# A change to a kernel

A Trainium2 kernel in Tile for eight cores. Each change is traced through the code before it is run; then its result is given, and at the end why.

## The inputs

From the reference program:

~~~python
kernel_name = 'mk_macaron_d1_jaxref_r8_69a1c3'
~~~

The reference program's inputs, by name, type and shape, before any split over the cores:

~~~text
L0_attn_x: bfloat16 [4, 1024, 128]
L0_attn_Wq: bfloat16 [128, 128]
L0_attn_bq: bfloat16 [128]
L0_attn_Wk: bfloat16 [128, 128]
L0_attn_bk: bfloat16 [128]
L0_attn_Wv: bfloat16 [128, 128]
L0_attn_bv: bfloat16 [128]
L0_attn_Wq2: bfloat16 [128, 128]
L0_attn_bq2: bfloat16 [128]
L0_attn_Wk2: bfloat16 [128, 128]
L0_attn_bk2: bfloat16 [128]
L0_attn_Wv2: bfloat16 [128, 128]
L0_attn_bv2: bfloat16 [128]
L0_attn_Wo: bfloat16 [128, 128]
L0_attn_bo: bfloat16 [128]
L0_attn_gamma: bfloat16 [128]
L0_attn_beta: bfloat16 [128]
L0_ffn_gate_w: bfloat16 [8, 128]
L0_ffn_w1: bfloat16 [8, 128, 512]
L0_ffn_b1: bfloat16 [8, 512]
L0_ffn_w2: bfloat16 [8, 512, 128]
L0_ffn_b2: bfloat16 [8, 128]
~~~

## The kernel

This version passes the check below.

~~~python
import concourse.bass as bass
import concourse.tile as tile
from concourse import mybir
from concourse.masks import make_identity
FP32 = mybir.dt.float32
BF16 = mybir.dt.bfloat16
ALU = mybir.AluOpType
ACTF = mybir.ActivationFunctionType
AX = mybir.AxisListType
def input_shard_spec():
    return {"L0_attn_x": (("core_a", "core_b"), "hbm", None)}
def kernel(tc, ins, outs):
    nc = tc.nc
    out = outs[0]
    pid = nc.partition_id()
    ALLC = [list(range(8))]
    with (
        tc.sbuf_pool(name="const", bufs=1) as cp,
        tc.sbuf_pool(name="work", bufs=2) as wp,
        tc.sbuf_pool(name="hid", bufs=3) as hp,
        tc.psum_pool(name="ph", bufs=4) as ph,
        tc.psum_pool(name="po", bufs=2) as po,
        tc.psum_pool(name="pt", bufs=2) as pt,
    ):
        nc.scalar.preload_act_table_set("natural_log_exp_and_others")
        x_sb = cp.tile([128, 4, 128], BF16, name="x_sb")
        nc.sync.dma_start(
            out=x_sb[:],
            in_=ins["L0_attn_x"][:, :, :].rearrange("b (p j) h -> p (b j) h", p=128),
        )
        g_sb = cp.tile([8, 128], BF16, name="g_sb")
        nc.sync.dma_start(out=g_sb[:], in_=ins["L0_ffn_gate_w"][:, :])
        w1_sb = cp.tile([128, 8, 512], BF16, name="w1_sb")
        w2_sb = cp.tile([128, 8, 4, 128], BF16, name="w2_sb")
        b1_sb = cp.tile([128, 8, 4], BF16, name="b1_sb")
        b2_sb = cp.tile([8, 128], BF16, name="b2_sb")
        w1v = ins["L0_ffn_w1"][:, :, :].rearrange("e h f -> h e f")
        w2v = ins["L0_ffn_w2"][:, :, :].rearrange("e (p c) h -> p e c h", c=4)
        nc.gpsimd.dma_start(
            out=b1_sb[:], in_=ins["L0_ffn_b1"][:, :].rearrange("e (p c) -> p e c", c=4)
        )
        for q in range(4):
            s = slice(2 * q, 2 * q + 2)
            nc.sync.dma_start(out=w1_sb[:, s, :], in_=w1v[:, s, :])
            nc.sync.dma_start(out=w2_sb[:, s, :, :], in_=w2v[:, s, :, :])
        nc.gpsimd.dma_start(out=b2_sb[:], in_=ins["L0_ffn_b2"][:, :])
        wa = {}
        for n in ("Wq", "Wk", "Wv", "Wq2", "Wk2", "Wv2", "Wo"):
            wa[n] = cp.tile([128, 128], BF16, name="a_" + n)
            nc.gpsimd.dma_start(out=wa[n][:], in_=ins["L0_attn_" + n][:, :])
        rows = cp.tile([1, 6, 128], BF16, name="rows")
        for i, n in enumerate(("bq", "bk", "bv", "bq2", "bk2", "bv2")):
            nc.gpsimd.dma_start(out=rows[:, i, :], in_=ins["L0_attn_" + n][:].unsqueeze(0))
        bcs = {}
        for n in ("bo", "gamma", "beta"):
            bcs[n] = cp.tile([128, 128], BF16, name="bc_" + n)
            nc.gpsimd.dma_start(
                out=bcs[n][:], in_=ins["L0_attn_" + n][:].partition_broadcast(128)
            )
        ident = cp.tile([128, 128], BF16, name="ident")
        make_identity(nc, ident[:])
        ones_row = cp.tile([1, 128], BF16, name="ones_row")
        nc.vector.memset(ones_row[:], 1.0)
        bmask = cp.tile([128, 16, 8], FP32, name="bmask")
        nc.gpsimd.memset(bmask[:], 1.0)
        nc.gpsimd.affine_select(
            out=bmask[:], in_=bmask[:], pattern=[[-8, 16], [0, 8]],
            compare_op=ALU.is_ge, fill=0.0, base=0, channel_multiplier=1,
        )
        nc.gpsimd.affine_select(
            out=bmask[:], in_=bmask[:], pattern=[[8, 16], [0, 8]],
            compare_op=ALU.is_ge, fill=0.0, base=7, channel_multiplier=-1,
        )
        epst = {}
        for i, v in enumerate((1e-5, 1e-3)):
            epst[v] = cp.tile([128, 1], FP32, name="eps%d" % i)
            nc.gpsimd.memset(epst[v][:], v)
        gT = cp.tile([128, 8], BF16, name="gT")
        pg = pt.tile([128, 8], BF16, name="pg", tag="t")
        nc.tensor.transpose(pg[:], g_sb[:], ident[:8, :8])
        nc.vector.tensor_copy(gT[:], pg[:])
        b1f = cp.tile([128, 8, 4], FP32, name="b1f")
        nc.vector.tensor_copy(b1f[:], b1_sb[:])
        wf = cp.tile([128, 3, 128], BF16, name="wf")
        bf = cp.tile([1, 3, 128], BF16, name="bfr")
        for i, n in enumerate(("q", "k", "v")):
            pw = pt.tile([128, 128], BF16, name="pw", tag="t")
            nc.tensor.transpose(pw[:], wa["W" + n][:], ident[:])
            wT = wp.tile([128, 128], BF16, name="wT")
            nc.scalar.copy(wT[:], pw[:])
            pw2 = pt.tile([128, 128], FP32, name="pw2", tag="t")
            nc.tensor.matmul(pw2[:], lhsT=wT[:], rhs=wa["W" + n + "2"][:], start=True, stop=True)
            nc.scalar.copy(wf[:, i, :], pw2[:])
            pb = pt.tile([128, 1], FP32, name="pb", tag="t")
            nc.tensor.matmul(pb[:], lhsT=rows[:, i, :], rhs=ones_row[:, :1], start=True, stop=True)
            bcol = wp.tile([128, 1], BF16, name="bcol")
            nc.vector.tensor_copy(bcol[:], pb[:])
            pb2 = pt.tile([1, 128], FP32, name="pb2", tag="t")
            nc.tensor.matmul(pb2[:], lhsT=bcol[:], rhs=wa["W" + n + "2"][:], start=True, stop=True)
            nc.vector.tensor_add(bf[:, i, :], pb2[:], rows[:, 3 + i, :])
        def ln_stats(src, eps, name):
            st = wp.tile([128, 4, 6], FP32, name="st_" + name)
            mv = wp.tile([128, 4, 2], FP32, name="mv_" + name)
            rs = wp.tile([128, 4], FP32, name="rs_" + name)
            for j in range(4):
                nc.vector.bn_stats(out=st[:, j, :], in_=src[:, j, :])
            for j in range(4):
                nc.vector.bn_aggr(out=mv[:, j, :], in_=st[:, j, :])
            nc.scalar.activation(rs[:], mv[:, :, 1], ACTF.Ln, bias=epst[eps][:])
            nc.scalar.activation(rs[:], rs[:], ACTF.Exp, scale=-0.5)
            return mv, rs
        def norm_T(src, name):
            mv, rs = ln_stats(src, 1e-5, name)
            xn = wp.tile([128, 4, 128], BF16, name="xn")
            xnT = wp.tile([128, 512], BF16, name="xnT")
            pT = pt.tile([128, 512], BF16, name="pT", tag="t")
            for j in range(4):
                nc.vector.tensor_scalar(
                    out=xn[:, j, :], in0=src[:, j, :], scalar1=mv[:, j, 0:1],
                    scalar2=rs[:, j : j + 1], op0=ALU.subtract, op1=ALU.mult,
                )
                nc.tensor.transpose(pT[:, 128 * j : 128 * j + 128], xn[:, j, :], ident[:])
            nc.scalar.copy(xnT[:], pT[:])
            return xn, xnT
        def ffn(src, name):
            xn, xnT = norm_T(src, name)
            lg = pt.tile([128, 4, 8], FP32, name="lg", tag="t")
            for j in range(4):
                nc.tensor.matmul(lg[:, j, :], lhsT=xnT[:, 128 * j : 128 * j + 128], rhs=gT[:], start=True, stop=True)
            lgs = wp.tile([128, 4, 8], FP32, name="lgs")
            nc.vector.tensor_copy(lgs[:], lg[:])
            mx = wp.tile([128, 4, 8], FP32, name="mx")
            for j in range(4):
                nc.vector.max(out=mx[:, j, :], in_=lgs[:, j, :])
            ex = wp.tile([128, 4, 8], FP32, name="ex")
            nc.vector.tensor_tensor(out=ex[:], in0=lgs[:], in1=mx[:, :, 0:1].to_broadcast([128, 4, 8]), op=ALU.subtract)
            nc.scalar.activation(ex[:], ex[:], ACTF.Exp)
            msk = wp.tile([128, 4, 8], FP32, name="msk")
            nc.vector.tensor_tensor(out=msk[:], in0=lgs[:], in1=mx[:, :, 1:2].to_broadcast([128, 4, 8]), op=ALU.is_ge)
            zs = wp.tile([128, 4], FP32, name="zs")
            nc.vector.reduce_sum(zs[:], ex[:], axis=AX.X)
            rz = wp.tile([128, 4], FP32, name="rz")
            nc.vector.reciprocal(rz[:], zs[:])
            wg = wp.tile([128, 4, 8], FP32, name="wg")
            nc.vector.scalar_tensor_tensor(out=wg[:], in0=ex[:], scalar=0.5, in1=msk[:], op0=ALU.mult, op1=ALU.mult)
            nc.vector.tensor_tensor(out=wg[:], in0=wg[:], in1=rz[:].unsqueeze(2).to_broadcast([128, 4, 8]), op=ALU.mult)
            wgb = wp.tile([128, 4, 8], BF16, name="wgb")
            nc.vector.tensor_copy(wgb[:], wg[:])
            pwT = pt.tile([8, 512], BF16, name="pwT", tag="t")
            for j in range(4):
                nc.tensor.transpose(pwT[:, 128 * j : 128 * j + 128], wgb[:, j, :], ident[:])
            wgT = wp.tile([8, 512], BF16, name="wgT")
            nc.vector.tensor_copy(wgT[:], pwT[:])
            pb2 = pt.tile([128, 4, 128], FP32, name="pbb", tag="t")
            for j in range(4):
                nc.tensor.matmul(pb2[:, j, :], lhsT=wgT[:, 128 * j : 128 * j + 128], rhs=b2_sb[:], start=True, stop=True)
            acc = cp.tile([128, 4, 128], FP32, name="acc_" + name)
            nc.vector.tensor_tensor(out=acc[:], in0=pb2[:], in1=src[:], op=ALU.add)
            hts = [None] * 8
            def up(e):
                hT = hp.tile([128, 4, 512], BF16, name="hT")
                hts[e] = hT
                for c in range(4):
                    p = ph.tile([128, 512], FP32, name="p_h")
                    nc.tensor.matmul(p[:], lhsT=w1_sb[:, e, c::4], rhs=xnT[:], start=True, stop=True)
                    if (c % 4) == 3:
                        nc.vector.tensor_scalar(
                            out=hT[:, c, :], in0=p[:], scalar1=b1f[:, e, c : c + 1], scalar2=0.0,
                            op0=ALU.add, op1=ALU.max,
                        )
                    else:
                        nc.scalar.activation(hT[:, c, :], p[:], ACTF.Relu, bias=b1f[:, e, c : c + 1])
            def down(e):
                hT = hts[e]
                p = po.tile([128, 4, 128], FP32, name="p_o")
                for j in range(4):
                    for c in range(4):
                        nc.tensor.matmul(
                            p[:, j, :], lhsT=hT[:, c, 128 * j : 128 * j + 128], rhs=w2_sb[:, e, c, :],
                            start=(c == 0), stop=(c == 3),
                        )
                for j in range(4):
                    nc.vector.scalar_tensor_tensor(
                        out=acc[:, j, :], in0=p[:, j, :], scalar=wg[:, j, e : e + 1], in1=acc[:, j, :],
                        op0=ALU.mult, op1=ALU.add,
                    )
            up(0)
            for e in range(8):
                if e < 7:
                    up(e + 1)
                down(e)
            return acc
        x1 = ffn(x_sb, "f1")
        xn, xnT = norm_T(x1, "at")
        qk = cp.tile([128, 4, 256], BF16, name="qk")
        vt = cp.tile([128, 4, 128], FP32, name="vt")
        for j in range(4):
            p = ph.tile([128, 384], FP32, name="p_qkv", tag="p_h")
            nc.tensor.matmul(p[:], lhsT=xnT[:, 128 * j : 128 * j + 128], rhs=wf[:].rearrange("p a b -> p (a b)"), start=True, stop=False)
            nc.tensor.matmul(p[:], lhsT=ones_row[:], rhs=bf[:].rearrange("p a b -> p (a b)"), start=False, stop=True)
            e1 = wp.tile([128, 256], BF16, name="e1")
            nc.scalar.activation(e1[:], p[:, :256], ACTF.Exp)
            nc.vector.tensor_scalar_min(e1[:], e1[:], 1.0)
            nc.vector.scalar_tensor_tensor(out=qk[:, j, :], in0=p[:, :256], scalar=0.0, in1=e1[:], op0=ALU.max, op1=ALU.add)
            nc.scalar.copy(vt[:, j, :], p[:, 256:])
        pS = pt.tile([128, 128], FP32, name="pS", tag="t")
        for j in range(4):
            nc.tensor.matmul(pS[:], lhsT=qk[:, j, :128], rhs=qk[:, j, 128:], start=(j == 0), stop=(j == 3))
        ST = cp.tile([128, 128], BF16, name="ST")
        nc.vector.tensor_tensor(out=ST[:], in0=pS[:], in1=bmask[:].rearrange("p a b -> p (a b)"), op=ALU.mult)
        pM = pt.tile([128, 128], FP32, name="pM", tag="t")
        nc.tensor.matmul(pM[:], lhsT=ST[:], rhs=wa["Wo"][:], start=True, stop=True)
        Mo = cp.tile([128, 128], BF16, name="Mo")
        nc.vector.tensor_copy(Mo[:], pM[:])
        Mall = cp.tile([128, 8, 128], BF16, name="Mall")
        with tc.collective(replica_groups=ALLC, shared_outs=[Mall[:]], sems=1) as cc:
            (rs_,) = cc.sems
            inc = cc.remote_dma_broadcast_einops(Mall[:], Mo[:], remote_sem=rs_, repeat="R p f -> S p R f")
            cc.wait_inc(rs_, inc, acquire=[Mall[:]])
        prod = cp.tile([128, 4, 128], FP32, name="prod")
        nc.vector.tensor_tensor(out=prod[:], in0=qk[:, :, :128], in1=qk[:, :, 128:], op=ALU.mult)
        qs = cp.tile([128, 64], FP32, name="qs")
        nc.vector.reduce_sum(qs[:], prod[:].rearrange("p j (h d) -> p (j h) d", d=8), axis=AX.X)
        nc.vector.tensor_scalar_add(qs[:], qs[:], 1e-6)
        nc.vector.reciprocal(qs[:], qs[:])
        vb = cp.tile([128, 4, 128], BF16, name="vb")
        nc.vector.tensor_tensor(
            out=vb[:].rearrange("p j (h d) -> p (j h) d", d=8),
            in0=vt[:].rearrange("p j (h d) -> p (j h) d", d=8),
            in1=qs[:].unsqueeze(2).to_broadcast([128, 64, 8]), op=ALU.mult,
        )
        pv = pt.tile([128, 512], BF16, name="pv", tag="t")
        for j in range(4):
            nc.tensor.transpose(pv[:, 128 * j : 128 * j + 128], vb[:, j, :], ident[:])
        vT = cp.tile([128, 512], BF16, name="vT")
        nc.scalar.copy(vT[:], pv[:])
        xb = cp.tile([128, 4, 128], FP32, name="xb")
        nc.gpsimd.tensor_tensor(out=xb[:], in0=xn[:], in1=bcs["bo"][:].unsqueeze(1).to_broadcast([128, 4, 128]), op=ALU.add)
        x1b = cp.tile([128, 4, 128], FP32, name="x1b")
        nc.gpsimd.tensor_tensor(out=x1b[:], in0=x1[:], in1=bcs["beta"][:].unsqueeze(1).to_broadcast([128, 4, 128]), op=ALU.add)
        base = (pid // 2) * 2
        y = cp.tile([128, 4, 128], FP32, name="y")
        py = po.tile([128, 4, 128], FP32, name="py", tag="p_o")
        Mp = cp.tile([128, 2, 128], BF16, name="Mp")
        nc.vector.tensor_copy(Mp[:], Mall[:, bass.ds(base, 2), :])
        for j in range(4):
            for i in range(2):
                nc.tensor.matmul(py[:, j, :], lhsT=vT[:, 128 * j : 128 * j + 128], rhs=Mp[:, i, :], start=(i == 0), stop=(i == 1))
        nc.vector.tensor_tensor(out=y[:], in0=py[:], in1=xb[:], op=ALU.add)
        mv, rs = ln_stats(y, 1e-3, "ln3")
        x2 = cp.tile([128, 4, 128], FP32, name="x2")
        for j in range(4):
            nc.vector.tensor_scalar(
                out=x2[:, j, :], in0=y[:, j, :], scalar1=mv[:, j, 0:1], scalar2=rs[:, j : j + 1],
                op0=ALU.subtract, op1=ALU.mult,
            )
        nc.vector.tensor_tensor(out=x2[:], in0=x2[:], in1=bcs["gamma"][:].unsqueeze(1).to_broadcast([128, 4, 128]), op=ALU.mult)
        nc.vector.tensor_tensor(out=x2[:], in0=x2[:], in1=x1b[:], op=ALU.add)
        x3 = ffn(x2, "f2")
        ob = cp.tile([128, 4, 128], BF16, name="ob")
        nc.vector.tensor_copy(ob[:], x3[:])
        oall = cp.tile([128, 8, 512], BF16, name="oall")
        with tc.collective(replica_groups=ALLC, shared_outs=[oall[:]], sems=1) as cc:
            (rs_,) = cc.sems
            inc = cc.remote_dma_broadcast_einops(
                oall[:], ob[:].rearrange("p j h -> p (j h)"), remote_sem=rs_, repeat="R p f -> S p R f"
            )
            cc.wait_inc(rs_, inc, acquire=[oall[:]])
        nc.sync.dma_start(
            out=out[:, :, :].flatten().rearrange("(r p f) -> p r f", r=8, p=128), in_=oall[:]
        )
~~~

## The check

Each version is built for the chip and then run in the instruction-level simulator with its race detector on. The run must end, and the outputs must be finite and agree with the reference within bounds. A version can fail by a data race, a semaphore race, a deadlock, NaN or inf, wrong values, a read of memory that it has not written, or a refusal by the build. The simulator fills memory that was never written with NaN and refuses most reads of bytes that still belong to an earlier tile. Tile gives a tile its slot at its first write; tiles of one tag take their slots in the order in which the code first writes them, while other ready work may be reordered; a deadlock over slots is found when the kernel is built. The race detector takes semaphore waits and drains, with what follows from them, as order. Queue order serves between TensorE's matmuls and transposes, except in the row-tile case below; on another engine it does not order a compute instruction's write after an earlier compute instruction's read, whatever the distance. It also counts as data races, when nothing orders them, two engines on one PSUM bank and 32-partition quadrant, reads included; two matmuls from different row tiles of one tiling mode into one bank and quadrant; and two Pool instructions in which different Q7 cores both read or both write the same 16 partitions, the cores being counted from each operand's start partition. A wait on an engine's compute instruction covers its earlier compute instructions. Most reads of SBUF or PSUM bytes last written under another tensor's name are refused, padding included.

## Change 1, to the kernel above

~~~diff
--- before.py
+++ after.py
@@ -8,60 +8,88 @@
 ACTF = mybir.ActivationFunctionType
 AX = mybir.AxisListType
 def input_shard_spec():
-    return {"L0_attn_x": (("core_a", "core_b"), "hbm", None)}
+    return {"L0_attn_x": (None, ("core_a", "core_b", "hbm"), None)}
 def kernel(tc, ins, outs):
     nc = tc.nc
     out = outs[0]
-    pid = nc.partition_id()
     ALLC = [list(range(8))]
+    NT = 4
+    NE = 8
     with (
         tc.sbuf_pool(name="const", bufs=1) as cp,
-        tc.sbuf_pool(name="work", bufs=2) as wp,
-        tc.sbuf_pool(name="hid", bufs=3) as hp,
-        tc.psum_pool(name="ph", bufs=4) as ph,
+        tc.sbuf_pool(name="work", bufs=3) as wp,
+        tc.sbuf_pool(name="hid", bufs=5) as hp,
+        tc.psum_pool(name="ph", bufs=3) as ph,
         tc.psum_pool(name="po", bufs=2) as po,
-        tc.psum_pool(name="pt", bufs=2) as pt,
+        tc.psum_pool(name="pt", bufs=3) as pt,
     ):
         nc.scalar.preload_act_table_set("natural_log_exp_and_others")
-        x_sb = cp.tile([128, 4, 128], BF16, name="x_sb")
-        nc.sync.dma_start(
-            out=x_sb[:],
-            in_=ins["L0_attn_x"][:, :, :].rearrange("b (p j) h -> p (b j) h", p=128),
-        )
+        x_sb = cp.tile([128, NT, 128], BF16, name="x_sb")
+        xv = ins["L0_attn_x"][:, :, :].rearrange("b p h -> p b h")
+        nc.sync.dma_start(out=x_sb[:, 0, :], in_=xv[:, 0, :])
+        w1_sb = cp.tile([128, NE, 512], BF16, name="w1_sb")
+        w1p = cp.tile([128, NE, 512], BF16, name="w1p")
+        w2_sb = cp.tile([128, NE, 4, 128], BF16, name="w2_sb")
+        b2_sb = cp.tile([8, 128], BF16, name="b2_sb")
         g_sb = cp.tile([8, 128], BF16, name="g_sb")
-        nc.sync.dma_start(out=g_sb[:], in_=ins["L0_ffn_gate_w"][:, :])
-        w1_sb = cp.tile([128, 8, 512], BF16, name="w1_sb")
-        w2_sb = cp.tile([128, 8, 4, 128], BF16, name="w2_sb")
-        b1_sb = cp.tile([128, 8, 4], BF16, name="b1_sb")
-        b2_sb = cp.tile([8, 128], BF16, name="b2_sb")
         w1v = ins["L0_ffn_w1"][:, :, :].rearrange("e h f -> h e f")
         w2v = ins["L0_ffn_w2"][:, :, :].rearrange("e (p c) h -> p e c h", c=4)
-        nc.gpsimd.dma_start(
-            out=b1_sb[:], in_=ins["L0_ffn_b1"][:, :].rearrange("e (p c) -> p e c", c=4)
-        )
-        for q in range(4):
+        nc.sync.dma_start(out=w1_sb[:, 0:2, :], in_=w1v[:, 0:2, :])
+        nc.scalar.dma_start(out=g_sb[:], in_=ins["L0_ffn_gate_w"][:, :])
+        nc.scalar.dma_start(
+            out=w1p[127:128, :, :], in_=ins["L0_ffn_b1"][:, :].unsqueeze(0)
+        )
+        nc.scalar.dma_start(out=x_sb[:, 1:4, :], in_=xv[:, 1:4, :])
+        nc.sync.dma_start(out=w2_sb[:, 0:2, :, :], in_=w2v[:, 0:2, :, :])
+        for q in range(1, 4):
             s = slice(2 * q, 2 * q + 2)
             nc.sync.dma_start(out=w1_sb[:, s, :], in_=w1v[:, s, :])
             nc.sync.dma_start(out=w2_sb[:, s, :, :], in_=w2v[:, s, :, :])
-        nc.gpsimd.dma_start(out=b2_sb[:], in_=ins["L0_ffn_b2"][:, :])
+        nc.sync.dma_start(out=b2_sb[:], in_=ins["L0_ffn_b2"][:, :])
         wa = {}
-        for n in ("Wq", "Wk", "Wv", "Wq2", "Wk2", "Wv2", "Wo"):
+        for n in ("Wq", "Wq2", "Wk", "Wk2", "Wv", "Wv2", "Wo"):
             wa[n] = cp.tile([128, 128], BF16, name="a_" + n)
-            nc.gpsimd.dma_start(out=wa[n][:], in_=ins["L0_attn_" + n][:, :])
-        rows = cp.tile([1, 6, 128], BF16, name="rows")
-        for i, n in enumerate(("bq", "bk", "bv", "bq2", "bk2", "bv2")):
-            nc.gpsimd.dma_start(out=rows[:, i, :], in_=ins["L0_attn_" + n][:].unsqueeze(0))
+            nc.sync.dma_start(out=wa[n][:], in_=ins["L0_attn_" + n][:, :])
+        rows = cp.tile([1, 7, 128], BF16, name="rows")
+        for i, n in enumerate(("bq", "bk", "bv", "bq2", "bk2", "bv2", "bo")):
+            nc.sync.dma_start(out=rows[:, i, :], in_=ins["L0_attn_" + n][:].unsqueeze(0))
         bcs = {}
-        for n in ("bo", "gamma", "beta"):
+        for n in ("gamma", "beta"):
             bcs[n] = cp.tile([128, 128], BF16, name="bc_" + n)
-            nc.gpsimd.dma_start(
+            nc.sync.dma_start(
                 out=bcs[n][:], in_=ins["L0_attn_" + n][:].partition_broadcast(128)
             )
         ident = cp.tile([128, 128], BF16, name="ident")
         make_identity(nc, ident[:])
+        T = cp.tile([128, 128], BF16, name="T")
+        nc.gpsimd.affine_select(
+            out=T[:], in_=ident[:], pattern=[[0, 128]], compare_op=ALU.is_gt,
+            fill=-1.0, base=127, channel_multiplier=-1,
+        )
+        nc.gpsimd.memset(T[:, 127:128], 0.0)
+        cst = {}
+        for i, v in enumerate((-0.5, -1.0)):
+            cst[v] = cp.tile([128, 1], FP32, name="cst%d" % i)
+            nc.gpsimd.memset(cst[v][:], v)
+        neg1 = cst[-1.0]
+        xnTs = {}
+        def make_xnT(phase):
+            t = cp.tile([128, NT, 128], BF16, name="xnT_" + phase)
+            nc.gpsimd.memset(t[96:128, :, :], 1.0)
+            xnTs[phase] = t
+        make_xnT("f1")
+        e127 = cp.tile([1, 128], BF16, name="e127")
+        nc.gpsimd.memset(e127[:], 0.0)
+        nc.gpsimd.memset(e127[:, 127:128], 1.0)
+        make_xnT("at")
         ones_row = cp.tile([1, 128], BF16, name="ones_row")
-        nc.vector.memset(ones_row[:], 1.0)
-        bmask = cp.tile([128, 16, 8], FP32, name="bmask")
+        nc.gpsimd.memset(ones_row[:], 1.0)
+        make_xnT("f2")
+        C = cp.tile([128, 128], BF16, name="C")
+        nc.gpsimd.tensor_scalar(
+            out=C[:], in0=ident[:], scalar1=-1.0 / 128, scalar2=None, op0=ALU.add
+        )
+        bmask = cp.tile([128, 16, 8], BF16, name="bmask")
         nc.gpsimd.memset(bmask[:], 1.0)
         nc.gpsimd.affine_select(
             out=bmask[:], in_=bmask[:], pattern=[[-8, 16], [0, 8]],
@@ -71,201 +99,248 @@
             out=bmask[:], in_=bmask[:], pattern=[[8, 16], [0, 8]],
             compare_op=ALU.is_ge, fill=0.0, base=7, channel_multiplier=-1,
         )
-        epst = {}
-        for i, v in enumerate((1e-5, 1e-3)):
-            epst[v] = cp.tile([128, 1], FP32, name="eps%d" % i)
-            nc.gpsimd.memset(epst[v][:], v)
+        dsel = cp.tile([128, 8], BF16, name="dsel")
+        dself = cp.tile([128, 8], FP32, name="dself")
+        nc.vector.reduce_sum(
+            dself[:], ident[:].rearrange("p (h d) -> p d h", d=8), axis=AX.X
+        )
+        nc.gpsimd.tensor_copy(dsel[:], dself[:])
+        def norm_T(src, t, phase, eng):
+            st = wp.tile([128, 6], FP32, name="st")
+            mv = wp.tile([128, 2], FP32, name="mv")
+            rs = wp.tile([128, 1], FP32, name="rs")
+            nc.vector.bn_stats(out=st[:], in_=src[:, t, :])
+            nc.vector.bn_aggr(out=mv[:], in_=st[:])
+            nc.gpsimd.tensor_scalar(out=rs[:], in0=mv[:, 1:2], scalar1=1e-5, scalar2=None, op0=ALU.add)
+            nc.gpsimd.tensor_tensor(out=rs[:], in0=rs[:], in1=cst[-0.5][:], op=ALU.pow)
+            xn = wp.tile([128, 128], BF16, name="xn")
+            eng.tensor_scalar(
+                out=xn[:], in0=src[:, t, :], scalar1=mv[:, 0:1], scalar2=rs[:],
+                op0=ALU.subtract, op1=ALU.mult,
+            )
+            pT = pt.tile([128, 128], BF16, name="pT", tag="t")
+            nc.tensor.transpose(pT[:], xn[:], ident[:])
+            nc.scalar.copy(xnTs[phase][:127, t, :], pT[:127, :])
+        gw = {}
+        def gate(phase, t):
+            lg = pt.tile([128, 8], FP32, name="lg", tag="t")
+            nc.tensor.matmul(lg[:], lhsT=xnTs[phase][:, t, :], rhs=gT[:], start=True, stop=True)
+            nm = wp.tile([128, 1], FP32, name="nm")
+            nc.vector.tensor_reduce(out=nm[:], in_=lg[:], op=ALU.min, axis=AX.X)
+            ex = wp.tile([128, 8], FP32, name="ex")
+            zs = wp.tile([128, 1], FP32, name="zs")
+            nc.scalar.activation(ex[:], lg[:], ACTF.Exp, bias=nm[:], scale=-1.0, accum_out=zs[:])
+            mx = wp.tile([128, 8], FP32, name="mx")
+            nc.vector.max(out=mx[:], in_=ex[:])
+            rz = wp.tile([128, 1], FP32, name="rz")
+            nc.gpsimd.tensor_tensor(out=rz[:], in0=zs[:], in1=cst[-1.0][:], op=ALU.pow)
+            msk = wp.tile([128, 8], FP32, name="msk")
+            nc.vector.scalar_tensor_tensor(
+                out=msk[:], in0=ex[:], scalar=mx[:, 1:2], in1=ex[:], op0=ALU.is_ge, op1=ALU.mult
+            )
+            wg = wp.tile([128, 8], FP32, name="wg_%s%d" % (phase, t), bufs=1)
+            nc.gpsimd.tensor_scalar(out=wg[:], in0=msk[:], scalar1=rz[:], scalar2=0.5, op0=ALU.mult, op1=ALU.mult)
+            wgb = wp.tile([128, 8], BF16, name="wgb_%s%d" % (phase, t), bufs=1)
+            nc.gpsimd.tensor_copy(wgb[:], wg[:])
+            gw[phase, t] = (wg, wgb)
+        def b2_base(phase, t, src):
+            wgb = gw[phase, t][1]
+            pw = pt.tile([8, 128], BF16, name="pwT", tag="t")
+            nc.tensor.transpose(pw[:], wgb[:], ident[:])
+            wgT = wp.tile([8, 128], BF16, name="wgT")
+            nc.scalar.copy(wgT[:], pw[:])
+            pb = pt.tile([128, 128], FP32, name="pb", tag="t")
+            nc.tensor.matmul(pb[:], lhsT=wgT[:], rhs=b2_sb[:], start=True, stop=True)
+            base = wp.tile([128, 128], FP32, name="base")
+            nc.vector.tensor_tensor(out=base[:], in0=pb[:], in1=src[:, t, :], op=ALU.add)
+            gw[phase, t] = (gw[phase, t][0], base)
+        ev_ctr = [0]
+        hts = {}
+        def evict_relu(dst, src):
+            k = ev_ctr[0]
+            ev_ctr[0] += 1
+            if k % 8 == 7:
+                nc.vector.tensor_scalar_max(dst, src, 0.0)
+            else:
+                nc.scalar.activation(dst, src, ACTF.Relu)
+        def up(phase, t, e):
+            p = ph.tile([128, 4, 128], FP32, name="p_h")
+            for c in range(4):
+                nc.tensor.matmul(p[:, c, :], lhsT=w1p[:, e, c::4], rhs=xnTs[phase][:, t, :], start=True, stop=True)
+            hT = hp.tile([128, 4, 128], BF16, name="hT")
+            evict_relu(hT[:], p[:])
+            hts[phase, t, e] = hT
+        def down(phase, t, e, acc, dst=None):
+            hT = hts.pop((phase, t, e))
+            p = po.tile([128, 128], FP32, name="p_o")
+            for c in range(4):
+                nc.tensor.matmul(p[:], lhsT=hT[:, c, :], rhs=w2_sb[:, e, c, :], start=(c == 0), stop=(c == 3))
+            wg, base = gw[phase, t]
+            nc.vector.scalar_tensor_tensor(
+                out=(acc[:, t, :] if (e < NE - 1 or dst is None) else dst),
+                in0=p[:], scalar=wg[:, e : e + 1],
+                in1=(base[:] if e == 0 else acc[:, t, :]), op0=ALU.mult, op1=ALU.add,
+            )
+        x1 = cp.tile([128, NT, 128], FP32, name="x1")
+        x1b = cp.tile([128, NT, 128], FP32, name="x1b")
+        x2 = cp.tile([128, NT, 128], FP32, name="x2")
+        x3 = cp.tile([128, NT, 128], FP32, name="x3")
+        LAG = 2
+        units = [(p_, t, e) for p_ in ("f1", "f2") for t in range(NT) for e in range(NE)]
         gT = cp.tile([128, 8], BF16, name="gT")
+        norm_T(x_sb, 0, "f1", nc.vector)
         pg = pt.tile([128, 8], BF16, name="pg", tag="t")
         nc.tensor.transpose(pg[:], g_sb[:], ident[:8, :8])
-        nc.vector.tensor_copy(gT[:], pg[:])
-        b1f = cp.tile([128, 8, 4], FP32, name="b1f")
-        nc.vector.tensor_copy(b1f[:], b1_sb[:])
+        gT0 = cp.tile([128, 8], BF16, name="gT0")
+        nc.vector.tensor_copy(gT0[:], pg[:])
+        pg2 = pt.tile([128, 8], FP32, name="pg2", tag="t")
+        nc.tensor.matmul(pg2[:], lhsT=T[:], rhs=gT0[:], start=True, stop=True)
+        nc.vector.tensor_scalar(out=gT[:], in0=pg2[:], scalar1=-1.0, scalar2=None, op0=ALU.mult)
+        def prep_w1(e):
+            pw = ph.tile([128, 512], FP32, name="pw1", tag="p_h")
+            nc.tensor.matmul(pw[:], lhsT=T[:], rhs=w1_sb[:, e, :], start=True, stop=True)
+            if e % 2 == 0:
+                nc.vector.tensor_copy(w1p[:127, e, :], pw[:127, :])
+            else:
+                nc.scalar.copy(w1p[:127, e, :], pw[:127, :])
         wf = cp.tile([128, 3, 128], BF16, name="wf")
-        bf = cp.tile([1, 3, 128], BF16, name="bfr")
-        for i, n in enumerate(("q", "k", "v")):
-            pw = pt.tile([128, 128], BF16, name="pw", tag="t")
-            nc.tensor.transpose(pw[:], wa["W" + n][:], ident[:])
-            wT = wp.tile([128, 128], BF16, name="wT")
-            nc.scalar.copy(wT[:], pw[:])
-            pw2 = pt.tile([128, 128], FP32, name="pw2", tag="t")
-            nc.tensor.matmul(pw2[:], lhsT=wT[:], rhs=wa["W" + n + "2"][:], start=True, stop=True)
-            nc.scalar.copy(wf[:, i, :], pw2[:])
-            pb = pt.tile([128, 1], FP32, name="pb", tag="t")
-            nc.tensor.matmul(pb[:], lhsT=rows[:, i, :], rhs=ones_row[:, :1], start=True, stop=True)
-            bcol = wp.tile([128, 1], BF16, name="bcol")
-            nc.vector.tensor_copy(bcol[:], pb[:])
-            pb2 = pt.tile([1, 128], FP32, name="pb2", tag="t")
-            nc.tensor.matmul(pb2[:], lhsT=bcol[:], rhs=wa["W" + n + "2"][:], start=True, stop=True)
-            nc.vector.tensor_add(bf[:, i, :], pb2[:], rows[:, 3 + i, :])
-        def ln_stats(src, eps, name):
-            st = wp.tile([128, 4, 6], FP32, name="st_" + name)
-            mv = wp.tile([128, 4, 2], FP32, name="mv_" + name)
-            rs = wp.tile([128, 4], FP32, name="rs_" + name)
-            for j in range(4):
-                nc.vector.bn_stats(out=st[:, j, :], in_=src[:, j, :])
-            for j in range(4):
-                nc.vector.bn_aggr(out=mv[:, j, :], in_=st[:, j, :])
-            nc.scalar.activation(rs[:], mv[:, :, 1], ACTF.Ln, bias=epst[eps][:])
-            nc.scalar.activation(rs[:], rs[:], ACTF.Exp, scale=-0.5)
-            return mv, rs
-        def norm_T(src, name):
-            mv, rs = ln_stats(src, 1e-5, name)
-            xn = wp.tile([128, 4, 128], BF16, name="xn")
-            xnT = wp.tile([128, 512], BF16, name="xnT")
-            pT = pt.tile([128, 512], BF16, name="pT", tag="t")
-            for j in range(4):
-                nc.vector.tensor_scalar(
-                    out=xn[:, j, :], in0=src[:, j, :], scalar1=mv[:, j, 0:1],
-                    scalar2=rs[:, j : j + 1], op0=ALU.subtract, op1=ALU.mult,
-                )
-                nc.tensor.transpose(pT[:, 128 * j : 128 * j + 128], xn[:, j, :], ident[:])
-            nc.scalar.copy(xnT[:], pT[:])
-            return xn, xnT
-        def ffn(src, name):
-            xn, xnT = norm_T(src, name)
-            lg = pt.tile([128, 4, 8], FP32, name="lg", tag="t")
-            for j in range(4):
-                nc.tensor.matmul(lg[:, j, :], lhsT=xnT[:, 128 * j : 128 * j + 128], rhs=gT[:], start=True, stop=True)
-            lgs = wp.tile([128, 4, 8], FP32, name="lgs")
-            nc.vector.tensor_copy(lgs[:], lg[:])
-            mx = wp.tile([128, 4, 8], FP32, name="mx")
-            for j in range(4):
-                nc.vector.max(out=mx[:, j, :], in_=lgs[:, j, :])
-            ex = wp.tile([128, 4, 8], FP32, name="ex")
-            nc.vector.tensor_tensor(out=ex[:], in0=lgs[:], in1=mx[:, :, 0:1].to_broadcast([128, 4, 8]), op=ALU.subtract)
-            nc.scalar.activation(ex[:], ex[:], ACTF.Exp)
-            msk = wp.tile([128, 4, 8], FP32, name="msk")
-            nc.vector.tensor_tensor(out=msk[:], in0=lgs[:], in1=mx[:, :, 1:2].to_broadcast([128, 4, 8]), op=ALU.is_ge)
-            zs = wp.tile([128, 4], FP32, name="zs")
-            nc.vector.reduce_sum(zs[:], ex[:], axis=AX.X)
-            rz = wp.tile([128, 4], FP32, name="rz")
-            nc.vector.reciprocal(rz[:], zs[:])
-            wg = wp.tile([128, 4, 8], FP32, name="wg")
-            nc.vector.scalar_tensor_tensor(out=wg[:], in0=ex[:], scalar=0.5, in1=msk[:], op0=ALU.mult, op1=ALU.mult)
-            nc.vector.tensor_tensor(out=wg[:], in0=wg[:], in1=rz[:].unsqueeze(2).to_broadcast([128, 4, 8]), op=ALU.mult)
-            wgb = wp.tile([128, 4, 8], BF16, name="wgb")
-            nc.vector.tensor_copy(wgb[:], wg[:])
-            pwT = pt.tile([8, 512], BF16, name="pwT", tag="t")
-            for j in range(4):
-                nc.tensor.transpose(pwT[:, 128 * j : 128 * j + 128], wgb[:, j, :], ident[:])
-            wgT = wp.tile([8, 512], BF16, name="wgT")
-            nc.vector.tensor_copy(wgT[:], pwT[:])
-            pb2 = pt.tile([128, 4, 128], FP32, name="pbb", tag="t")
-            for j in range(4):
-                nc.tensor.matmul(pb2[:, j, :], lhsT=wgT[:, 128 * j : 128 * j + 128], rhs=b2_sb[:], start=True, stop=True)
-            acc = cp.tile([128, 4, 128], FP32, name="acc_" + name)
-            nc.vector.tensor_tensor(out=acc[:], in0=pb2[:], in1=src[:], op=ALU.add)
-            hts = [None] * 8
-            def up(e):
-                hT = hp.tile([128, 4, 512], BF16, name="hT")
-                hts[e] = hT
-                for c in range(4):
-                    p = ph.tile([128, 512], FP32, name="p_h")
-                    nc.tensor.matmul(p[:], lhsT=w1_sb[:, e, c::4], rhs=xnT[:], start=True, stop=True)
-                    if (c % 4) == 3:
-                        nc.vector.tensor_scalar(
-                            out=hT[:, c, :], in0=p[:], scalar1=b1f[:, e, c : c + 1], scalar2=0.0,
-                            op0=ALU.add, op1=ALU.max,
+        Woc = cp.tile([128, 2, 128], BF16, name="Woc")
+        R = cp.tile([128, 2, 128], BF16, name="R")
+        def attn_weights():
+            for i, n in enumerate(("q", "k", "v")):
+                pw = pt.tile([128, 128], FP32, name="pwt", tag="t")
+                nc.tensor.matmul(pw[:], lhsT=wa["W" + n][:], rhs=T[:], start=True, stop=False)
+                nc.tensor.matmul(pw[:], lhsT=rows[:, i, :], rhs=e127[:], start=False, stop=True)
+                wT = wp.tile([128, 128], BF16, name="wT")
+                nc.vector.tensor_copy(wT[:], pw[:])
+                pw2 = pt.tile([128, 128], FP32, name="pw2", tag="t")
+                nc.tensor.matmul(pw2[:], lhsT=wT[:], rhs=wa["W" + n + "2"][:], start=True, stop=False)
+                nc.tensor.matmul(pw2[:], lhsT=e127[:], rhs=rows[:, 3 + i, :], start=False, stop=(i == 2))
+                if i < 2:
+                    nc.tensor.matmul(pw2[:], lhsT=e127[:], rhs=ones_row[:], start=False, stop=True)
+                nc.scalar.copy(wf[:, i, :], pw2[:])
+        def attn_weights2():
+            pw = pt.tile([128, 128], BF16, name="pwo", tag="t")
+            nc.tensor.transpose(pw[:], wa["Wo"][:], ident[:])
+            woT = wp.tile([128, 128], BF16, name="wT")
+            nc.scalar.copy(woT[:], pw[:])
+            pw = pt.tile([128, 128], FP32, name="pwt", tag="t")
+            nc.tensor.matmul(pw[:], lhsT=ident[:], rhs=T[:], start=True, stop=False)
+            nc.tensor.matmul(pw[:], lhsT=rows[:, 6, :], rhs=e127[:], start=False, stop=True)
+            RT = wp.tile([128, 128], BF16, name="wT")
+            nc.scalar.copy(RT[:], pw[:])
+            for w_, dst in ((woT, Woc), (RT, R)):
+                pw2 = pt.tile([128, 128], FP32, name="pw2", tag="t")
+                nc.tensor.matmul(pw2[:], lhsT=w_[:], rhs=C[:], start=True, stop=True)
+                nc.scalar.copy(dst[:, 0, :], pw2[:])
+                nc.gpsimd.tensor_tensor(out=dst[:, 1, :], in0=dst[:, 0, :], in1=bcs["gamma"][:], op=ALU.mult)
+        vT = cp.tile([128, NT, 128], BF16, name="vT")
+        sS = cp.tile([128, NT, 8], FP32, name="sS")
+        sall = cp.tile([128, NT, 8, 8], FP32, name="sall")
+        def attn_a(t, cc):
+            norm_T(x1, t, "at", nc.gpsimd)
+            xnT = xnTs["at"][:, t, :]
+            p = pt.tile([128, 384], FP32, name="p_qkv", tag="t")
+            nc.tensor.matmul(p[:], lhsT=xnT, rhs=wf[:].rearrange("p a b -> p (a b)"), start=True, stop=True)
+            e1 = wp.tile([128, 256], BF16, name="e1")
+            nc.scalar.activation(e1[:], p[:, :256], ACTF.Exp, bias=neg1[:])
+            qk = wp.tile([128, 256], BF16, name="qk")
+            nc.vector.scalar_tensor_tensor(
+                out=qk[:], in0=e1[:], scalar=1.0, in1=p[:, :256], op0=ALU.min, op1=ALU.max
+            )
+            pS = pt.tile([128, 128], FP32, name="pS", tag="t")
+            nc.tensor.matmul(pS[:], lhsT=qk[:, 128:], rhs=qk[:, :128], start=True, stop=True)
+            Sm = wp.tile([128, 128], BF16, name="Sm")
+            nc.vector.tensor_tensor(out=Sm[:], in0=pS[:], in1=bmask[:].rearrange("p a b -> p (a b)"), op=ALU.mult)
+            pc = pt.tile([128, 8], FP32, name="pc", tag="t")
+            nc.tensor.matmul(pc[:], lhsT=Sm[:], rhs=dsel[:], start=True, stop=True)
+            nc.vector.tensor_copy(sS[:, t, :], pc[:])
+            inc = cc.remote_dma_broadcast_einops(
+                sall[:, t, :, :], sS[:, t, :], remote_sem=cc.sems[t], repeat="R p f -> S p R f"
+            )
+            cc.wait_inc(cc.sems[t], inc, acquire=[sall[:, t, :, :]])
+            prod = wp.tile([128, 128], FP32, name="prod")
+            nc.gpsimd.tensor_tensor(out=prod[:], in0=qk[:, :128], in1=qk[:, 128:], op=ALU.mult)
+            qs = wp.tile([128, 16], FP32, name="qs")
+            nc.vector.reduce_sum(qs[:], prod[:].rearrange("p (h d) -> p h d", d=8), axis=AX.X)
+            nc.gpsimd.tensor_scalar(out=qs[:], in0=qs[:], scalar1=1e-6, scalar2=None, op0=ALU.add)
+            nc.gpsimd.tensor_tensor(out=qs[:], in0=qs[:], in1=cst[-1.0][:].to_broadcast([128, 16]), op=ALU.pow)
+            vb = wp.tile([128, 128], BF16, name="vb")
+            nc.vector.tensor_tensor(
+                out=vb[:].rearrange("p (h d) -> p h d", d=8),
+                in0=p[:, 256:].rearrange("p (h d) -> p h d", d=8),
+                in1=qs[:].unsqueeze(2).to_broadcast([128, 16, 8]), op=ALU.mult,
+            )
+            pv = pt.tile([128, 128], BF16, name="pv", tag="t")
+            nc.tensor.transpose(pv[:], vb[:], ident[:])
+            nc.scalar.copy(vT[:, t, :], pv[:])
+            nc.gpsimd.tensor_tensor(out=x1b[:, t, :], in0=x1[:, t, :], in1=bcs["beta"][:], op=ALU.add)
+        def attn_b(t):
+            s8 = wp.tile([128, 8], FP32, name="s8")
+            nc.vector.reduce_sum(s8[:], sall[:, t, :, :].rearrange("p r f -> p f r"), axis=AX.X)
+            ST = wp.tile([128, 16, 8], BF16, name="ST")
+            nc.gpsimd.tensor_tensor(
+                out=ST[:], in0=bmask[:], in1=s8[:].unsqueeze(1).to_broadcast([128, 16, 8]), op=ALU.mult
+            )
+            pM = pt.tile([128, 256], FP32, name="pM", tag="t")
+            nc.tensor.matmul(pM[:], lhsT=ST[:].rearrange("p a b -> p (a b)"), rhs=Woc[:].rearrange("p a b -> p (a b)"), start=True, stop=True)
+            M = wp.tile([128, 256], BF16, name="M")
+            nc.scalar.copy(M[:], pM[:])
+            py = pt.tile([128, 2, 128], FP32, name="py", tag="t")
+            pyf = py[:].rearrange("p a b -> p (a b)")
+            nc.tensor.matmul(pyf, lhsT=xnTs["at"][:, t, :], rhs=R[:].rearrange("p a b -> p (a b)"), start=True, stop=False)
+            nc.tensor.matmul(pyf, lhsT=vT[:, t, :], rhs=M[:], start=False, stop=True)
+            ss = wp.tile([128, 1], FP32, name="ss")
+            junk = wp.tile([128, 128], BF16, name="junk")
+            nc.scalar.activation(junk[:], py[:, 0, :], ACTF.Square, accum_out=ss[:])
+            rs = wp.tile([128, 1], FP32, name="rs3")
+            nc.gpsimd.tensor_scalar(out=rs[:], in0=ss[:], scalar1=1.0 / 128, scalar2=1e-3, op0=ALU.mult, op1=ALU.add)
+            nc.gpsimd.tensor_tensor(out=rs[:], in0=rs[:], in1=cst[-0.5][:], op=ALU.pow)
+            nc.vector.scalar_tensor_tensor(
+                out=x2[:, t, :], in0=py[:, 1, :], scalar=rs[:], in1=x1b[:, t, :], op0=ALU.mult, op1=ALU.add
+            )
+            norm_T(x2, t, "f2", nc.gpsimd)
+            gate("f2", t)
+            b2_base("f2", t, x2)
+        obs = cp.tile([128, NT, 128], BF16, name="obs")
+        oall = [cp.tile([128, 8, 128], BF16, name="oall%d" % t) for t in range(NT)]
+        outv = out[:, :, :].rearrange("b (r p) f -> p b r f", r=8)
+        with tc.collective(replica_groups=ALLC, shared_outs=[sall[:]] + [o[:] for o in oall], sems=8) as cc:
+            prep_w1(0)
+            gate("f1", 0)
+            prep_w1(1)
+            for t in range(1, NT):
+                norm_T(x_sb, t, "f1", nc.vector)
+            for i, u in enumerate(units):
+                p_, t, e = u
+                if p_ == "f1" and t == 0 and e + LAG < NE:
+                    prep_w1(e + LAG)
+                if i == 0:
+                    for k in range(LAG):
+                        up(*units[k])
+                    b2_base("f1", 0, x_sb)
+                if i + LAG < len(units):
+                    up(*units[i + LAG])
+                down(p_, t, e, x1 if p_ == "f1" else x3, dst=(obs[:, t, :] if p_ == "f2" else None))
+                if p_ == "f1" and t < NT - 1 and e == 3:
+                    gate("f1", t + 1)
+                    b2_base("f1", t + 1, x_sb)
+                if e == NE - 1:
+                    if p_ == "f1":
+                        if t == 0:
+                            attn_weights()
+                        attn_a(t, cc)
+                        if t == 0:
+                            attn_weights2()
+                        if t == 2:
+                            attn_b(0)
+                        if t == 3:
+                            attn_b(1)
+                    else:
+                        inc = cc.remote_dma_broadcast_einops(
+                            oall[t][:], obs[:, t, :], remote_sem=cc.sems[4 + t], repeat="R p f -> S p R f"
                         )
-                    else:
-                        nc.scalar.activation(hT[:, c, :], p[:], ACTF.Relu, bias=b1f[:, e, c : c + 1])
-            def down(e):
-                hT = hts[e]
-                p = po.tile([128, 4, 128], FP32, name="p_o")
-                for j in range(4):
-                    for c in range(4):
-                        nc.tensor.matmul(
-                            p[:, j, :], lhsT=hT[:, c, 128 * j : 128 * j + 128], rhs=w2_sb[:, e, c, :],
-                            start=(c == 0), stop=(c == 3),
-                        )
-                for j in range(4):
-                    nc.vector.scalar_tensor_tensor(
-                        out=acc[:, j, :], in0=p[:, j, :], scalar=wg[:, j, e : e + 1], in1=acc[:, j, :],
-                        op0=ALU.mult, op1=ALU.add,
-                    )
-            up(0)
-            for e in range(8):
-                if e < 7:
-                    up(e + 1)
-                down(e)
-            return acc
-        x1 = ffn(x_sb, "f1")
-        xn, xnT = norm_T(x1, "at")
-        qk = cp.tile([128, 4, 256], BF16, name="qk")
-        vt = cp.tile([128, 4, 128], FP32, name="vt")
-        for j in range(4):
-            p = ph.tile([128, 384], FP32, name="p_qkv", tag="p_h")
-            nc.tensor.matmul(p[:], lhsT=xnT[:, 128 * j : 128 * j + 128], rhs=wf[:].rearrange("p a b -> p (a b)"), start=True, stop=False)
-            nc.tensor.matmul(p[:], lhsT=ones_row[:], rhs=bf[:].rearrange("p a b -> p (a b)"), start=False, stop=True)
-            e1 = wp.tile([128, 256], BF16, name="e1")
-            nc.scalar.activation(e1[:], p[:, :256], ACTF.Exp)
-            nc.vector.tensor_scalar_min(e1[:], e1[:], 1.0)
-            nc.vector.scalar_tensor_tensor(out=qk[:, j, :], in0=p[:, :256], scalar=0.0, in1=e1[:], op0=ALU.max, op1=ALU.add)
-            nc.scalar.copy(vt[:, j, :], p[:, 256:])
-        pS = pt.tile([128, 128], FP32, name="pS", tag="t")
-        for j in range(4):
-            nc.tensor.matmul(pS[:], lhsT=qk[:, j, :128], rhs=qk[:, j, 128:], start=(j == 0), stop=(j == 3))
-        ST = cp.tile([128, 128], BF16, name="ST")
-        nc.vector.tensor_tensor(out=ST[:], in0=pS[:], in1=bmask[:].rearrange("p a b -> p (a b)"), op=ALU.mult)
-        pM = pt.tile([128, 128], FP32, name="pM", tag="t")
-        nc.tensor.matmul(pM[:], lhsT=ST[:], rhs=wa["Wo"][:], start=True, stop=True)
-        Mo = cp.tile([128, 128], BF16, name="Mo")
-        nc.vector.tensor_copy(Mo[:], pM[:])
-        Mall = cp.tile([128, 8, 128], BF16, name="Mall")
-        with tc.collective(replica_groups=ALLC, shared_outs=[Mall[:]], sems=1) as cc:
-            (rs_,) = cc.sems
-            inc = cc.remote_dma_broadcast_einops(Mall[:], Mo[:], remote_sem=rs_, repeat="R p f -> S p R f")
-            cc.wait_inc(rs_, inc, acquire=[Mall[:]])
-        prod = cp.tile([128, 4, 128], FP32, name="prod")
-        nc.vector.tensor_tensor(out=prod[:], in0=qk[:, :, :128], in1=qk[:, :, 128:], op=ALU.mult)
-        qs = cp.tile([128, 64], FP32, name="qs")
-        nc.vector.reduce_sum(qs[:], prod[:].rearrange("p j (h d) -> p (j h) d", d=8), axis=AX.X)
-        nc.vector.tensor_scalar_add(qs[:], qs[:], 1e-6)
-        nc.vector.reciprocal(qs[:], qs[:])
-        vb = cp.tile([128, 4, 128], BF16, name="vb")
-        nc.vector.tensor_tensor(
-            out=vb[:].rearrange("p j (h d) -> p (j h) d", d=8),
-            in0=vt[:].rearrange("p j (h d) -> p (j h) d", d=8),
-            in1=qs[:].unsqueeze(2).to_broadcast([128, 64, 8]), op=ALU.mult,
-        )
-        pv = pt.tile([128, 512], BF16, name="pv", tag="t")
-        for j in range(4):
-            nc.tensor.transpose(pv[:, 128 * j : 128 * j + 128], vb[:, j, :], ident[:])
-        vT = cp.tile([128, 512], BF16, name="vT")
-        nc.scalar.copy(vT[:], pv[:])
-        xb = cp.tile([128, 4, 128], FP32, name="xb")
-        nc.gpsimd.tensor_tensor(out=xb[:], in0=xn[:], in1=bcs["bo"][:].unsqueeze(1).to_broadcast([128, 4, 128]), op=ALU.add)
-        x1b = cp.tile([128, 4, 128], FP32, name="x1b")
-        nc.gpsimd.tensor_tensor(out=x1b[:], in0=x1[:], in1=bcs["beta"][:].unsqueeze(1).to_broadcast([128, 4, 128]), op=ALU.add)
-        base = (pid // 2) * 2
-        y = cp.tile([128, 4, 128], FP32, name="y")
-        py = po.tile([128, 4, 128], FP32, name="py", tag="p_o")
-        Mp = cp.tile([128, 2, 128], BF16, name="Mp")
-        nc.vector.tensor_copy(Mp[:], Mall[:, bass.ds(base, 2), :])
-        for j in range(4):
-            for i in range(2):
-                nc.tensor.matmul(py[:, j, :], lhsT=vT[:, 128 * j : 128 * j + 128], rhs=Mp[:, i, :], start=(i == 0), stop=(i == 1))
-        nc.vector.tensor_tensor(out=y[:], in0=py[:], in1=xb[:], op=ALU.add)
-        mv, rs = ln_stats(y, 1e-3, "ln3")
-        x2 = cp.tile([128, 4, 128], FP32, name="x2")
-        for j in range(4):
-            nc.vector.tensor_scalar(
-                out=x2[:, j, :], in0=y[:, j, :], scalar1=mv[:, j, 0:1], scalar2=rs[:, j : j + 1],
-                op0=ALU.subtract, op1=ALU.mult,
-            )
-        nc.vector.tensor_tensor(out=x2[:], in0=x2[:], in1=bcs["gamma"][:].unsqueeze(1).to_broadcast([128, 4, 128]), op=ALU.mult)
-        nc.vector.tensor_tensor(out=x2[:], in0=x2[:], in1=x1b[:], op=ALU.add)
-        x3 = ffn(x2, "f2")
-        ob = cp.tile([128, 4, 128], BF16, name="ob")
-        nc.vector.tensor_copy(ob[:], x3[:])
-        oall = cp.tile([128, 8, 512], BF16, name="oall")
-        with tc.collective(replica_groups=ALLC, shared_outs=[oall[:]], sems=1) as cc:
-            (rs_,) = cc.sems
-            inc = cc.remote_dma_broadcast_einops(
-                oall[:], ob[:].rearrange("p j h -> p (j h)"), remote_sem=rs_, repeat="R p f -> S p R f"
-            )
-            cc.wait_inc(rs_, inc, acquire=[oall[:]])
-        nc.sync.dma_start(
-            out=out[:, :, :].flatten().rearrange("(r p f) -> p r f", r=8, p=128), in_=oall[:]
-        )
+                        cc.wait_inc(cc.sems[4 + t], inc, acquire=[oall[t][:]])
+                        nc.sync.dma_start(out=outv[:, t, :, :], in_=oall[t][:])
+                        if t < 2:
+                            attn_b(t + 2)
~~~

### Trace

1. The diff in order.
- The input spec moves from batch sharding to sequence sharding, `pid` goes, and pools become work 3, hid 5, ph 3, po 2, pt 3.
- Loads move to the sync and scalar queues, and `w1p` row 127 receives `b1`.
- Constants `T`, `cst`, `xnTs`, `e127`, `C` and bf16 `bmask` are built on Pool, and `dsel` by a Vector sum that Pool copies.
- `norm_T`, `gate`, `b2_base`, `up` and `down` become per tile of 128 tokens.
- Weights are folded into `w1p`, `wf`, `Woc` and `R`.
- Attention splits into `attn_a` and `attn_b`, with `sall` shared.
- One collective carries 8 semaphores, and the output leaves in four pieces.

2. Sharding. The old output view `(r p f)` with r=8, p=128, f=512 gives 4096 tokens of 128: 4 batches of 1024, two cores per batch. Now each core holds [4, 128, 128], so `xv[:, 1:4, :]` is legal. `outv` is `b (r p) f -> p b r f` with r=8, p=128. Tile t is batch t, and core r holds rows 128r onward. The axis order core_a, core_b, hbm matches the rank order the old `(pid // 2) * 2` relied on. Since every core holds part of every batch, the sum over all eight ranks in `attn_b` is the right sum, and `pid` is not needed.

3. `T`. `base=127, channel_multiplier=-1` with is_gt keeps rows 0..126 of the identity and fills row 127 with -1; column 127 is then zeroed. `lhsT=T, rhs=w1_sb` gives w1[m]-w1[127] for m<127. A normalised row sums to about zero, so dropping feature 127 is exact up to bf16 rounding. Partition 127 of `xnTs` stays 1.0: the memset covers 96..127 and the copy writes `[:127, t, :]`. Row 127 of `w1p` is `b1`, written by the scalar-queue DMA, while `prep_w1` writes `[:127, e, :]`. Every byte read by `w1p[:, e, c::4]` therefore has a writer under that name. Column c+4m agrees with `w2v`'s `(p c)`.

4. Gate. `gT` is negated, so `lg` is minus the logits, and the min `nm` is minus the maximum. `scale=-1.0, bias=nm` gives exp(l-max), with its sum in `zs`. The mask compares with `mx[:, 1:2]` and multiplies by `ex`, then by rz and 0.5: the old formula. Row 127 of `gT` is zero, so the ones row adds nothing.

5. Attention projections. `lhsT=wa, rhs=T` gives the transposed folded W; `rows`×`e127` puts the bias in column 127. After W2, row 127 holds bq@Wq2+bq2, plus 1 for q and k. With `p` one larger, max(min(exp(p-1),1), p) equals elu+1 on both sides of zero. The bf16 rounding of a bias near 1 is about 2^-8, small.

6. State. `pS` is [k, q]; `dsel[k, d]` is 1 where k%8=d, so `pc[q, d]` is the block of the masked matrix. Summed over ranks and spread by `bmask`, `ST` is [q, k] as before. `woT` and `C` give Wo·C, and `RT` gives centred identity and centred bo. 127/128 is exact in bf16. The centred `py[:, 0]` has mean zero, so the Square sum over 128 is the variance; `py[:, 1]` carries gamma, and `x1b` adds beta. Values agree.

7. PSUM. Banks are 3+2+3=8, and the largest tile is 2048 bytes. Does tag "t" with three slots deadlock in `attn_a`? First writes run pT, p, pS, pc, pv. `p` lives until `vb`; pS and pc occupy the other two slots and drain through Sm and the sS copy. `vb` needs only qk, qs and p, none of which waits for a later "t" tile. In `attn_b`, pM and py drain in turn. No cycle. Each of the four `start=True` matmuls in `up` is complete on its own columns, so clearing the bank's bits loses nothing.

8. Work slots. `base` has 3 slots: f1 0, 1, 2, then f1 3 at i=19, f2 0 at i=23, f2 1 at i=31. Taking f2 0 needs f1 1, last read at i=8; f2 1 needs f1 2, last read at i=16. `hT` has 5 slots and at most three live. `wg_…` have their own tags.

9. Loop order. i=0: `prep_w1(2)`, up 0, up 1, `b2_base`, up 2, down 0. i=6 reads `xnTs["f1"]` tile 1, normalised before the loop. i=30 runs up(f2,0,0), and attn_b(0) ran at i=23. i=46 reads f2 tile 2, made by attn_b(2) at i=39; i=54 reads tile 3, made at i=47. At i=63 nothing is prefetched.

10. Engines. Pool operands: mv, rs, zs, x1, x2, qk, s8 are all SBUF; p, pS, pM and py are read by Vector, Scalar or neither. Vector forms take one PSUM tensor each: `in0=e1, in1=p`; `in0=p, in1=base or acc`. The Trainium skill forbids Pool in PSUM and a second PSUM input on Vector; both hold. Scalar and Vector reading `p` or `py` share a bank; Tile's bank tracking serialises them.

11. Collectives. Each broadcast has its own semaphore, `cc.sems[t]` or `cc.sems[4 + t]`, so the increments of two broadcasts cannot meet one wait. `acquire` names the slice read by `s8` or the output DMA. The slices of `sS` and `obs` are not rewritten. How one collective orders several broadcasts lies in unseen builder lines.

12. Pool start partitions. `nc.gpsimd.memset(t[96:128, :, :], 1.0)` starts at 96, so its cores counted from the start are 0 and 1. The neighbouring `cst` memset and the `C` operation reach partitions 96..127 with cores 6 and 7. Do they touch the same bytes? They write other tiles; no second Pool instruction writes `xnTs`, and ScalarE's copy overlapping the memset is a tracked dependency. If the check counts partitions irrespective of bytes, these neighbours would be a race when nothing orders them, and no data dependency orders `cst1` and the f1 memset. This remains the open risk.

13. Weighing. Algebra, slots, lag indices and operands all close. The riskiest new access is the partial Pool memset at partition 96; on a same-bytes reading it is closed by `xnTs` having no other Pool writer. Second is the shared collective. The forecast is a pass, with a data race as the main alternative.

Verdict before the run: it passes the check (chance of passing: 60 in 100).

### Result

The version passed the check.

## Why change 1 passed

A near version was refused by the build:

~~~text
AssertionError: tensor_scalar on nc.gpsimd: op0=add and op1=pow must each be one of bypass, add, subtract, mult, max, min, is_equal, is_gt, is_ge, is_le, is_lt, the Pool engine's TENSOR_SCALAR op set (neuron-cc: NCC_IXCG966 "Instruction engine check failed (Pool)"; a bit-vector op pair is a Vector-engine-only form there, NCC_IBIR766). not_equal and the bit-vector ops run on nc.vector.tensor_scalar; divide, pow, mod and abs_max on neither engine's tensor_scalar
~~~

From that version to this one:

~~~diff
--- before.py
+++ after.py
@@ -68,10 +68,9 @@
         )
         nc.gpsimd.memset(T[:, 127:128], 0.0)
-        epst = {}
-        for i, v in enumerate((1e-5, 1e-3)):
-            epst[v] = cp.tile([128, 1], FP32, name="eps%d" % i)
-            nc.gpsimd.memset(epst[v][:], v)
-        neg1 = cp.tile([128, 1], FP32, name="neg1")
-        nc.gpsimd.memset(neg1[:], -1.0)
+        cst = {}
+        for i, v in enumerate((-0.5, -1.0)):
+            cst[v] = cp.tile([128, 1], FP32, name="cst%d" % i)
+            nc.gpsimd.memset(cst[v][:], v)
+        neg1 = cst[-1.0]
         xnTs = {}
         def make_xnT(phase):
@@ -113,7 +112,6 @@
             nc.vector.bn_stats(out=st[:], in_=src[:, t, :])
             nc.vector.bn_aggr(out=mv[:], in_=st[:])
-            nc.gpsimd.tensor_scalar(
-                out=rs[:], in0=mv[:, 1:2], scalar1=1e-5, scalar2=-0.5, op0=ALU.add, op1=ALU.pow
-            )
+            nc.gpsimd.tensor_scalar(out=rs[:], in0=mv[:, 1:2], scalar1=1e-5, scalar2=None, op0=ALU.add)
+            nc.gpsimd.tensor_tensor(out=rs[:], in0=rs[:], in1=cst[-0.5][:], op=ALU.pow)
             xn = wp.tile([128, 128], BF16, name="xn")
             eng.tensor_scalar(
@@ -136,5 +134,5 @@
             nc.vector.max(out=mx[:], in_=ex[:])
             rz = wp.tile([128, 1], FP32, name="rz")
-            nc.gpsimd.tensor_scalar(out=rz[:], in0=zs[:], scalar1=-1.0, scalar2=0.5, op0=ALU.pow, op1=ALU.mult)
+            nc.gpsimd.tensor_tensor(out=rz[:], in0=zs[:], in1=cst[-1.0][:], op=ALU.pow)
             msk = wp.tile([128, 8], FP32, name="msk")
             nc.vector.scalar_tensor_tensor(
@@ -142,5 +140,5 @@
             )
             wg = wp.tile([128, 8], FP32, name="wg_%s%d" % (phase, t), bufs=1)
-            nc.gpsimd.tensor_scalar(out=wg[:], in0=msk[:], scalar1=rz[:], scalar2=None, op0=ALU.mult)
+            nc.gpsimd.tensor_scalar(out=wg[:], in0=msk[:], scalar1=rz[:], scalar2=0.5, op0=ALU.mult, op1=ALU.mult)
             wgb = wp.tile([128, 8], BF16, name="wgb_%s%d" % (phase, t), bufs=1)
             nc.gpsimd.tensor_copy(wgb[:], wg[:])
@@ -266,5 +264,6 @@
             qs = wp.tile([128, 16], FP32, name="qs")
             nc.vector.reduce_sum(qs[:], prod[:].rearrange("p (h d) -> p h d", d=8), axis=AX.X)
-            nc.gpsimd.tensor_scalar(out=qs[:], in0=qs[:], scalar1=1e-6, scalar2=-1.0, op0=ALU.add, op1=ALU.pow)
+            nc.gpsimd.tensor_scalar(out=qs[:], in0=qs[:], scalar1=1e-6, scalar2=None, op0=ALU.add)
+            nc.gpsimd.tensor_tensor(out=qs[:], in0=qs[:], in1=cst[-1.0][:].to_broadcast([128, 16]), op=ALU.pow)
             vb = wp.tile([128, 128], BF16, name="vb")
             nc.vector.tensor_tensor(
@@ -296,8 +295,6 @@
             nc.scalar.activation(junk[:], py[:, 0, :], ACTF.Square, accum_out=ss[:])
             rs = wp.tile([128, 1], FP32, name="rs3")
-            nc.gpsimd.tensor_scalar(
-                out=rs[:], in0=ss[:], scalar1=128e-3, scalar2=-0.5, op0=ALU.add, op1=ALU.pow
-            )
-            nc.gpsimd.tensor_scalar(out=rs[:], in0=rs[:], scalar1=128.0**0.5, scalar2=None, op0=ALU.mult)
+            nc.gpsimd.tensor_scalar(out=rs[:], in0=ss[:], scalar1=1.0 / 128, scalar2=1e-3, op0=ALU.mult, op1=ALU.add)
+            nc.gpsimd.tensor_tensor(out=rs[:], in0=rs[:], in1=cst[-0.5][:], op=ALU.pow)
             nc.vector.scalar_tensor_tensor(
                 out=x2[:, t, :], in0=py[:, 1, :], scalar=rs[:], in1=x1b[:, t, :], op0=ALU.mult, op1=ALU.add
~~~

The weakest place is the power function on Pool. The kernel needs inverse square roots in `norm_T` and `attn_b` and reciprocals in `gate` and `attn_a`, and all four are powers computed on `nc.gpsimd`.

The near version put the exponent into `tensor_scalar` as an immediate: three times as `op0=ALU.add, op1=ALU.pow`, once as `op0=ALU.pow, op1=ALU.mult`. The build refused an add/pow pair; likely the one in `norm_T`, which is traced first. The rule comes from the message: Pool's `tensor_scalar` takes only the listed ops, and pow runs on neither engine's `tensor_scalar`.

This version keeps add and mult in `tensor_scalar` and gives each power to `tensor_tensor`, as in `in1=cst[-0.5][:], op=ALU.pow`. The exponents are written by `nc.gpsimd.memset(cst[v][:], v)`.

The arithmetic is unchanged. The 0.5 taken from `rz` reappears as `scalar2=0.5` in `wg`. In `attn_b`, (ss + 0.128)^-0.5 times the root of 128 equals (ss/128 + 0.001)^-0.5.

The passing build shows that this builder accepts pow in Pool's `tensor_tensor`. A chip was not run.

The trace in hindsight. The forecast was right. The reasons miss the risk that the near version met, however. Step 10 tested the memory of Pool's operands (and Vector's PSUM inputs) but never asked which ALU ops Pool's `tensor_scalar` and `tensor_tensor` accept, so step 13's "operands all close" went further than the work. None of the four `op=ALU.pow` lines is quoted.

Steps 3 to 6 on the folded algebra, step 8 on the slots and step 9 on the lag indices recount correctly. Step 11 left the builder's ordering of several broadcasts open; the pass shows no fault in it. Step 12's open risk also ended without a reported race, though the pass alone does not say whether different bytes or some wait cleared it.

To carry over. When a change moves arithmetic to Pool, check each instruction's ALU ops as well as its operands' memory: pow is refused in `tensor_scalar`, while this build accepted it in `nc.gpsimd.tensor_tensor` with the exponent held in a tile.
